# A change to a kernel

A Trainium2 kernel in Tile for eight cores. Each change is traced through the code before it is run; then its result is given, and at the end why.

## The inputs

From the reference program:

~~~python
kernel_name = 'mk_recurrent_d1_jaxref_r8_0072ec'
~~~

The reference program's inputs, by name, type and shape, before any split over the cores:

~~~text
L0_attn_X: bfloat16 [4, 1024, 256]
L0_attn_Wq: bfloat16 [256, 256]
L0_attn_Wk: bfloat16 [256, 256]
L0_attn_Wv: bfloat16 [256, 256]
L0_attn_Wo: bfloat16 [256, 256]
L0_ffn_SU_ug: bfloat16 [256]
L0_ffn_SU_dp: bfloat16 [1024]
L0_ffn_Wscale_ug: bfloat16 [2048]
L0_ffn_Wscale_dp: bfloat16 [256]
L0_ffn_W_up: bfloat16 [1024, 256]
L0_ffn_W_gate: bfloat16 [1024, 256]
L0_ffn_W_down: bfloat16 [256, 1024]
~~~

## The kernel

This version passes the check below. Parts that the changes do not touch are left out, as marked.

~~~python
from contextlib import ExitStack
import ml_dtypes
import numpy as np
import concourse.bass as bass
from concourse import mybir
from concourse.replica_groups import get_dma_mask_from_physical, logical_to_physical_core_id
from concourse.kernels.custom_comms.mesh import tile_mesh_allgather_device
from concourse.libnrt import PhysicalAddress
BF = mybir.dt.bfloat16
F32 = mybir.dt.float32
ACT = mybir.ActivationFunctionType
ALU = mybir.AluOpType
ET = mybir.EngineType
NP_BF = ml_dtypes.bfloat16
T, D, H, DH, INTER = 1024, 256, 16, 16, 1024
KB = 8
NARMS = 128
N_WARM, WARM_FROM = 12, 16
ALL = ("core_a", "core_b", "hbm")
def input_shard_spec():
    return {
        "L0_attn_X": (("core_a", "core_b"), None, None),
        "L0_ffn_W_gate": (ALL, None),
        "L0_ffn_W_up": (ALL, None),
        "L0_ffn_W_down": (ALL, None),
    }
def _consts():
    ident = np.eye(128)
# ... lines 29 to 56 left out
        pos = (np.arange(KB)[:, None] * 128 + tok[None, :]).reshape(-1).astype(np.float32)
# ... lines 58 to 67 left out
LAT = {"PE": 0.2, "ACT": 0.13, "DVE": 0.16, "POOL": 0.17, "NET": 0.0}
CUTS = [(0, 2), (2, 3), (3, 4)]
MODE = 0.11
P = {"wkrel": 4.55, "wv": -9, "k2": 0.04, "w": 1.0, "x2": 2.0, "x3": 4.5, "wo": 5.0, "clr": 8, "f0": 6.0, "fstep": 0.55, "out": [10.5, 11.5, 15.5, 16.5], "fin": [12, 13, 16, 17]}
class Plan:
    def __init__(self, banks):
        self.nodes, self.banks, self.limit = [], banks, {}
    def add(self, eng, dur, pos, fn, deps=(), take=0, tag="m", frees=(), mode=None, rel=0.0):
        n = dict(i=len(self.nodes), eng=eng, dur=dur, pos=pos, fn=fn, deps=[d for d in deps if d is not None], take=take, tag=tag, frees=list(frees), mode=mode, rel=rel, end=None, got=[])
        self.nodes.append(n)
        return n
    def order(self):
        t, free, used = 0.0, list(range(self.banks)), {}
        busy = {}
        mode = None
# ... lines 83 to 149 left out
def kernel(tc, ins, outs):
# ... lines 151 to 165 left out
    ):
        regions.enter_context(tc.manual_schedule(engines={ET.PE, ET.DVE, ET.Activation, ET.Pool}))
        def load(eng, key, p):
            n, cols = ins[key].shape[0] // p, ins[key].shape[1]
            t = cp.tile([p, n, cols], BF, name=key)
            eng.dma_start(out=t[:], in_=ins[key].rearrange("(t p) d -> p t d", p=p))
            return t
        xb = cp.tile([128, KB, D], BF, name="xb")
        xv = x_d[0].rearrange("(k p) d -> p k d", p=128)
        nc.sync.dma_start(out=xb[:, 0:2, :], in_=xv[:, 0:2, :])
        fixed = cp.tile([128, 512], BF, name="fixed")
        nc.scalar.dma_start(out=fixed[:], in_=fixed_d[:, :])
        ident, pad, dup = fixed[:, 0:128], fixed[:, 128:384], fixed[:, 384:512]
# ... lines 179 to 181 left out
        pmt = cp.tile([128, 192], BF, name="pmt")
# ... lines 183 to 185 left out
        cst = cp.tile([128, T], BF, name="cst")
# ... lines 187 to 194 left out
        vec = cp.tile([128, 13], BF, name="vec")
# ... lines 196 to 202 left out
        late = cp.tile([128, 260], BF, name="late")
# ... lines 204 to 206 left out
        xo = cp.tile([128, 4, D], BF, name="xo")
# ... lines 208 to 211 left out
        banks = [pp.tile([128, 512], F32, name=f"bank{i}") for i in range(8)]
        def f32(b, pat, **kw):
            return banks[b][:].rearrange(pat, **kw)
        def bf16(b, pat, **kw):
            return banks[b][:].bitcast(BF)[:, 0:512].rearrange(pat, **kw)
        plan = Plan(8)
        add = plan.add
        warm = cp.tile([128, 512], BF, name="warm")
        nc.vector.memset(warm[:].bitcast(F32), 0.0)
        eps = cp.tile([128, 1], F32, name="eps")
        nc.vector.memset(eps[:], 1e-5)
        std = cp.tile([128, 4], F32, name="std")
        nc.scalar.activation(out=std[:, 3:4], in_=eps[:], func=ACT.Sqrt)
        mhalf = cp.tile([128, 4], F32, name="mhalf")
        nc.vector.memset(mhalf[:], -0.5)
        def keep_warm(bank, n, cols=512):
            for _ in range(n):
                nc.tensor.matmul(banks[bank][:, 0:cols], lhsT=warm[:, 0:128], rhs=warm[:, 0:cols], start=True, stop=True)
        keep_warm(7, 6)
        va = cp.tile([128, KB, H, 32], BF, name="va")
        nc.gpsimd.memset(va[:, 0:2, :, 16:32], 1.0)
        nc.gpsimd.memset(va[:, 2:8, :, 16:32], 1.0)
        vcopy, acopy = nc.vector.tensor_copy, nc.scalar.copy
        PE, AC, DV, PL = "PE", "ACT", "DVE", "POOL"
        DENSE, ROWS, COLS = "dense", "rows", "cols"
        def chain(pos, pe_dur, pe_fn, evac, deps=(), mode=DENSE, rel=0.0):
            a = add(PE, pe_dur, pos, pe_fn, deps, take=1, mode=mode, rel=rel)
            return add(evac[0], evac[1], pos + 0.01, lambda _: evac[2](a["got"][0]), [a], frees=[(a, [0])])
        wqT = cp.tile([128, 2, 512], BF, name="wqT")
        wkT = cp.tile([128, 2, 512], BF, name="wkT")
        wvT = cp.tile([128, 2, 256], BF, name="wvT")
        def prep_qk(pos, w, wt, rel):
            def pe(it):
                def fn(got):
                    for ot in range(2):
                        nc.tensor.matmul(banks[got[0]][:, ot * 256 : ot * 256 + 256], lhsT=w[:, ot, it * 128 : it * 128 + 128], rhs=pad, start=True, stop=True)
                return fn
            return [
                chain(pos + 0.02 * it, 0.3, pe(it), (AC, 0.48, lambda b, it=it: acopy(out=wt[:, it, :], in_=banks[b][:])), rel=rel)
                for it in range(2)
            ]
        def prep_v(pos):
            def pe(got):
                pt = bf16(got[0], "p (i o f) -> p i o f", i=2, o=2)
                for it in range(2):
                    for o in range(2):
                        nc.tensor.transpose(pt[:, it, o, :], wv[:, o, it * 128 : it * 128 + 128], ident)
            return chain(pos, 0.26, pe, (AC, 0.48, lambda b: acopy(out=wvT[:], in_=bf16(b, "p (i f) -> p i f", i=2))), rel=5.9)
        ones = cp.tile([128, 128], BF, name="ones")
        nc.gpsimd.memset(ones[:], 1.0)
        wsq = cp.tile([128, 2, 2, 256], BF, name="wsq")
        wn = cp.tile([128, 2], F32, name="wn")
        fits = cp.tile([128, 1], BF, name="fits")
        tame = cp.tile([128, 1], F32, name="tame")
        shrink = cp.tile([128, 1], F32, name="shrink")
        regrow = cp.tile([128, 1], F32, name="regrow")
        def magnitude(pos):
            def norm_q(_):
                nc.scalar.activation(out=wsq[:, 0], in_=wq[:], func=ACT.Square, accum_out=wn[:, 0:1])
            def norm_k(_):
                nc.vector.scalar_tensor_tensor(out=wsq[:, 1], in0=wk[:], scalar=1.0, in1=wk[:], op0=ALU.mult, op1=ALU.mult, accum_out=wn[:, 1:2])
            def small(_):
                nc.vector.tensor_scalar(out=fits[:], in0=wn[:, 0:1], scalar1=wn[:, 1:2], scalar2=144.0, op0=ALU.mult, op1=ALU.is_le)
            def factor(b):
                nc.vector.tensor_scalar(out=tame[:], in0=banks[b][:, 0:1], scalar1=127.5, scalar2=None, op0=ALU.is_ge)
                nc.vector.tensor_scalar(out=shrink[:], in0=tame[:], scalar1=1.0 - 2.0**-20, scalar2=2.0**-20, op0=ALU.mult, op1=ALU.add)
# ... lines 278 to 283 left out
        st = cp.tile([128, KB, 6], F32, name="st")
        mv = cp.tile([128, KB, 2], F32, name="mv")
        rs = cp.tile([128, KB], F32, name="rs")
        xn = cp.tile([128, KB, D], BF, name="xn")
        xnT = cp.tile([128, 2, KB, 128], BF, name="xnT")
        qp = cp.tile([128, 4, 512], BF, name="qp")
        qT = cp.tile([128, 4, 512], BF, name="qT")
        kT = cp.tile([128, 4, T], BF, name="kT")
        def stats(pos, c, rel):
            def bn(k):
                return lambda _: nc.vector.bn_stats(out=st[:, k, :], in_=xb[:, k, :])
            def fn(_):
                for k in (2 * c, 2 * c + 1):
                    nc.vector.bn_aggr(out=mv[:, k, :], in_=st[:, k, :])
            return add(DV, 0.16, pos, fn, [add(DV, 0.34, pos, bn(k), rel=rel) for k in (2 * c, 2 * c + 1)])
        def pool_rstd(pos, k0, k1, deps):
            def fn(_):
                nc.gpsimd.tensor_scalar(out=rs[:, k0:k1], in0=mv[:, k0:k1, 1], scalar1=1e-5, scalar2=None, op0=ALU.add)
                nc.gpsimd.tensor_tensor(out=rs[:, k0:k1], in0=rs[:, k0:k1], in1=mhalf[:, 0 : k1 - k0], op=ALU.pow)
            return add(PL, 0.6 + 0.19 * (k1 - k0), pos, fn, deps)
        def act_rstd(pos, dep):
            a = add(AC, 0.19, pos, lambda _: nc.scalar.activation(out=std[:, 0:2], in_=mv[:, 0:2, 1], func=ACT.Sqrt, bias=eps[:]), [dep])
            return add(DV, 0.09, pos, lambda _: nc.vector.reciprocal(out=rs[:, 0:2], in_=std[:, 0:2]), [a])
        def normed(pos, c, dep, rel=0.0):
            k0 = 2 * c
            def norm(_):
                for k in range(k0, k0 + 2):
                    nc.vector.tensor_scalar(out=xn[:, k, :], in0=xb[:, k, :], scalar1=mv[:, k, 0:1], scalar2=rs[:, k : k + 1], op0=ALU.subtract, op1=ALU.mult)
            def pe(got):
                pt = bf16(got[0], "p (d k f) -> p d k f", d=2, k=2)
                for k in range(2):
                    for dt in range(2):
                        nc.tensor.transpose(pt[:, dt, k, :], xn[:, k0 + k, dt * 128 : dt * 128 + 128], perm)
            a = add(DV, 0.52, pos, norm, [dep])
            return chain(
                pos, 0.26, pe,
                (DV, 0.33, lambda b: vcopy(out=xnT[:, :, k0 : k0 + 2, :], in_=bf16(b, "p (d k f) -> p d k f", d=2, k=2))), [a], rel=rel,
            )
        def proj(pos, c, x, wq_, wk_, wv_, eng):
            k0, n0 = 2 * c, c * 128
            def q_pe(got):
                ps = f32(got[0], "p (t q) -> p t q", t=4)
                for t in range(4):
                    for it in range(2):
                        nc.tensor.matmul(ps[:, t, :], lhsT=wqT[:, it, t * 128 : t * 128 + 128], rhs=xnT[:, it, k0 : k0 + 2, 0:64], start=it == 0, stop=it == 1)
            def q_rope(b):
                tab = cst[:].rearrange("p (k j) -> p k j", j=128)[:, k0 : k0 + 2, 0:64]
                ps = f32(b, "p (t k j) -> p t k j", t=4, k=2)
                for t in range(0, 4, 2):
                    nc.vector.tensor_tensor(
                        out=qp[:, t : t + 2, n0 : n0 + 128].rearrange("p t (k j) -> p t k j", j=64),
                        in0=ps[:, t : t + 2], in1=tab.unsqueeze(1).broadcast_to([128, 2, 2, 64]), op=ALU.mult,
                    )
            def d_pe(got):
                nc.tensor.matmul(f32(got[0], "p (t q) -> p t q", t=4), lhsT=dup, rhs=qp[:, :, n0 : n0 + 128], start=True, stop=True)
            def k_pe(k):
                def fn(got):
                    ps = f32(got[0], "p (t n) -> p t n", t=4)
                    for t in range(4):
                        for it in range(2):
                            nc.tensor.matmul(ps[:, t, :], lhsT=wkT[:, it, t * 128 : t * 128 + 128], rhs=xnT[:, it, k, :], start=it == 0, stop=it == 1)
                return fn
            def k_rope(k):
                return lambda b: nc.vector.tensor_tensor(
                    out=kT[:, :, k * 128 : k * 128 + 128], in0=f32(b, "p (t n) -> p t n", t=4),
                    in1=cst[:, k * 128 : k * 128 + 128].unsqueeze(1).broadcast_to([128, 4, 128]), op=ALU.mult,
                )
            def v_pe(got):
                ps = f32(got[0], "p (k n) -> p k n", k=2)
                for k in range(2):
                    for it in range(2):
                        nc.tensor.matmul(ps[:, k, :], lhsT=xnT[:, it, k0 + k, :], rhs=wvT[:, it, :], start=it == 0, stop=it == 1)
            def q_fn(out, in_):
                if eng == AC:
                    nc.scalar.activation(out=out, in_=in_, func=ACT.Copy, scale=shrink[:])
                else:
                    nc.vector.tensor_scalar(out=out, in0=in_, scalar1=shrink[:], scalar2=None, op0=ALU.mult)
            cp_fn, cp_t = (acopy, 0.48) if eng == AC else (vcopy, 0.6)
            q = chain(pos, 0.53, q_pe, (DV, 0.68, q_rope), [x] + wq_)
            k_0 = chain(pos + 0.02, 0.53, k_pe(k0), (DV, 0.61, k_rope(k0)), [x] + wk_)
            q = chain(pos + 0.03, 0.26, d_pe, (eng, cp_t, lambda b: q_fn(qT[:, :, n0 : n0 + 128], f32(b, "p (t q) -> p t q", t=4))), [q, fitted])
            k_2 = chain(pos + P["k2"], 0.53, k_pe(k0 + 1), (DV, 0.61, k_rope(k0 + 1)), [x] + wk_)
            v = chain(pos + 0.3, 0.53, v_pe, (eng, cp_t, lambda b: cp_fn(out=va[:, k0 : k0 + 2, :, 0:16], in_=f32(b, "p (k h e) -> p k h e", k=2, e=16))), [x, wv_])
            return (q, k_0, k_2), v
        starts = {}
        nosync = mybir.DependencyInfo(mybir.DependencyClass.NoSync, mybir.DependencyReason.DATA)
        units = []
        for c in range(4):
            order = [2 * c, 2 * c + 1] + list(range(2 * c))
            units += [(c, k, n == 0, n == len(order) - 1) for n, k in enumerate(order)]
        ptiles, acc_node, sum_node = {}, {}, {}
        def attend(n, qk, v, acc_free):
            c, k, first, final = units[n]
            diag = k >= 2 * c
            q0 = 64 if k == 2 * c + 1 else 0
            nq = 128 - q0
            full = q0 == 0
            def scores(got):
                for t in range(4):
                    for r in range(4):
                        nc.tensor.matmul(
                            banks[got[r]][:, t * nq : (t + 1) * nq],
                            lhsT=kT[32 * r : 32 * r + 32, t, k * 128 : k * 128 + 128],
                            rhs=qT[32 * r : 32 * r + 32, t, c * 128 + q0 : c * 128 + 128],
                            start=True, stop=True,
                        )
            sc = add(PE, 0.27 if full else 0.14, n - 1.6, scores, qk, take=4, tag="sc", mode=ROWS)
            ready = []
            for r in range(4):
                def ex(_, r=r):
                    p = wp.tile([128, 4, nq], BF, tag=f"p{nq}", bufs=16 if full else 8, name="p")
                    ptiles[n, r] = p
                    nc.scalar.activation(out=p[:], in_=banks[sc["got"][r]][:, 0 : 4 * nq].rearrange("p (t q) -> p t q", t=4), func=ACT.Exp, scale=0.25)
                e = add(AC, 0.48 if full else 0.265, n + 0.01 * r, ex, [sc], frees=[(sc, [r])])
                if diag:
                    eng = (DV, nc.vector, 0.2) if r % 2 else (PL, nc.gpsimd, 0.63)
                    def mk(_, r=r, eng=eng):
                        d = ptiles[n, r][:, :, 0:64]
                        eng[1].tensor_tensor(out=d, in0=d, in1=mask.unsqueeze(1).broadcast_to([128, 4, 64]), op=ALU.mult)
                    e = add(eng[0], eng[2], n + 0.01 * r, mk, [e])
                ready.append(e)
            def products(s0, s1, acc_of, lhsT, flag):
                def fn(got):
                    if first:
                        acc_of[c] = got[0]
                    acc = f32(acc_of[c], "p (s q) -> p s q", s=4)
                    for s in range(s0, s1):
                        for t in range(4):
                            opens = first and s == 0
                            mm = nc.tensor.matmul(
                                acc[32 * t : 32 * t + 32, s, q0:128], lhsT=lhsT(t, s), rhs=ptiles[n, s][:, t, :],
                                start=opens, stop=final, skip_group_check=True,
                            )
                            if opens:
                                starts[flag, c, t] = mm
                            elif first:
                                tc.add_manual_dep(mm.ins, starts[flag, c, t].ins.name, nosync, reason="start flag first")
                return fn
            def step(pos, s0, s1, acc_of, lhsT, flag, before, more):
                return add(
                    PE, (0.27 if full else 0.14) * (s1 - s0) / 4, pos, products(s0, s1, acc_of, lhsT, flag), ready[s0:s1] + more + ([] if first else before),
                    take=1 if first else 0, tag="acc", mode=COLS,
                )
            value = lambda t, s: va[:, k, 4 * t + s, :]
            if c < 3:
                return [step(n - 0.5, 0, 4, acc_node, value, "v", pvs[n - 1] if n else [], [v] + ([acc_free] if acc_free else []))]
            cuts = CUTS if final else [(0, 4)]
            return [
                m
                for s0, s1 in cuts
                for m in (
                    step(n - 0.51, s0, s1, sum_node, lambda t, s: ones[:, 0:32], "l", pvs[n - 1], []),
                    step(n - 0.5, s0, s1, acc_node, value, "v", pvs[n - 1], [v] + ([acc_free] if acc_free else [])),
                )
            ]
        wop = cp.tile([128, 2, 4, 4, 32], BF, name="wop")
        woT = cp.tile([128, 4, 256], BF, name="woT")
        def wo_prep(pos):
            def padded(_):
                nc.gpsimd.memset(wop[:].rearrange("p o s t e -> p (o s t e)").bitcast(F32), 0.0)
                for o in range(2):
                    nc.gpsimd.tensor_copy(out=wop[:, o, :, :, 0:16], in_=wo[:, o, :].rearrange("p (t s e) -> p s t e", s=4, e=16))
            a = add(PL, 1.15, pos, padded, rel=10.3)
            def pe(s):
                def fn(got):
                    pt = bf16(got[0], "p (j o f) -> p j o f", j=2, o=2)
                    for j in range(2):
                        for o in range(2):
                            nc.tensor.transpose(pt[:, j, o, :], wop[:, o, s + j, :, :].rearrange("p t e -> p (t e)"), ident)
                return fn
            return [
                chain(pos + 0.5, 0.26, pe(s), (DV, 0.33, lambda b, s=s: vcopy(out=woT[:, s : s + 2, :], in_=bf16(b, "p (j f) -> p j f", j=2))), [a])
                for s in (0, 2)
            ]
        lsum = cp.tile([128, 3, 16], F32, name="lsum")
        sane = cp.tile([128, 48], F32, name="sane")
        sane3 = cp.tile([128, 512], F32, name="sane3")
        count = cp.tile([128, 2], F32, name="count")
        count16 = cp.tile([128, 1], BF, name="count16")
        flag = cp.tile([128, 2], BF, name="flag")
        flags = cp.tile([128, 8, 2], BF, name="flags")
        verdict = cp.tile([128, 1], mybir.dt.int32, name="verdict")
        def check(pos, sums, last):
            def in_range(_):
                flat = lsum[:].rearrange("p c h -> p (c h)")
                nc.vector.tensor_scalar(out=sane[:], in0=flat, scalar1=tame[:], scalar2=1e-30, op0=ALU.mult, op1=ALU.is_ge)
                nc.vector.scalar_tensor_tensor(out=sane[:], in0=flat, scalar=1e30, in1=sane[:], op0=ALU.is_le, op1=ALU.mult, accum_out=count[:, 0:1])
            def last_in_range(_):
                flat = rsum[:].rearrange("p s q -> p (s q)")
                nc.vector.tensor_scalar(out=sane3[:], in0=flat, scalar1=1e-30, scalar2=None, op0=ALU.is_ge)
                nc.vector.scalar_tensor_tensor(out=sane3[:], in0=flat, scalar=1e30, in1=sane3[:], op0=ALU.is_le, op1=ALU.mult, accum_out=count[:, 1:2])
                nc.vector.tensor_scalar(out=count16[:], in0=count[:, 0:1], scalar1=count[:, 1:2], scalar2=559.5, op0=ALU.add, op1=ALU.is_ge)
            a = add(DV, 0.4, pos - 5, in_range, sums)
            a = add(DV, 1.2, pos, last_in_range, [a, last])
            b = chain(
                pos, 0.06, lambda got: nc.tensor.matmul(banks[got[0]][:, 0:1], lhsT=ones[:], rhs=count16[:], start=True, stop=True),
                (DV, 0.1, lambda b: nc.vector.tensor_scalar(out=flag[:], in0=banks[b][:, 0:1].broadcast_to([128, 2]), scalar1=127.5, scalar2=None, op0=ALU.is_lt)), [a],
            )
            return add(PL, 0.2, pos, lambda _: sender[0].remote_dma_broadcast_einops(flags[:], flag[:], remote_sem=sender[0].sems[4], repeat="R p f -> S p R f"), [b, opened])
        res = [cp.tile([128, D], BF, name=f"res{c}") for c in range(4)]
        sums = []
        def out_rows(pos, c, hs, parts, wo_, gate):
            sg = wp.tile([128, D], F32, tag="sg", bufs=4, name="sg")
            def s_pe(s0, s1):
                def fn(_):
                    for s in range(s0, s1):
                        nc.tensor.matmul(banks[sp["got"][0]][:, 0:256], lhsT=hTs[c][:, s, :], rhs=woT[:, s, :], start=s == 0, stop=s == 3)
                return fn
            sp = last = add(PE, 0.13 * (parts[0][1] - parts[0][0]), pos + 0.04, s_pe(*parts[0]), [hs[0], gate] + wo_, take=1, mode=DENSE)
            for h, (s0, s1) in zip(hs[1:], parts[1:]):
                last = add(PE, 0.13 * (s1 - s0), pos + 0.04, s_pe(s0, s1), [h, last], mode=DENSE)
            o = add(DV, 0.34, pos + 0.05, lambda _: nc.vector.tensor_tensor(out=sg[:], in0=banks[sp["got"][0]][:, 0:256], in1=g[:, c, :], op=ALU.mult), [last], frees=[(sp, [0])])
            o = add(DV, 0.34, pos + 0.05, lambda _: nc.vector.scalar_tensor_tensor(out=res[c][:], in0=sg[:], scalar=0.5, in1=xo[:, c, :], op0=ALU.mult, op1=ALU.add), [o])
            return add(PL, 2.5, pos + 0.05, lambda _: send(c, res[c]), [o, opened])
        hTs = {}
        def finish(pos, c, last_pv, wo_, gate):
            ob = wp.tile([128, 4, 128], BF, tag="ob", bufs=4, name="ob")
            rec = wp.tile([128, 16], BF, tag="rec", bufs=4, name="rec")
            rl = wp.tile([128, 4, 4, 32], BF, tag="rl", bufs=4, name="rl")
            hT = hTs[c] = wp.tile([128, 4, 128], BF, tag="hT", bufs=4, name="hT")
            first_pv = [n for n in range(len(units)) if units[n][0] == c and units[n][2]][0]
            copied = add(DV, 0.6, pos - 5, lambda _: vcopy(out=ob[:], in_=f32(acc_node[c], "p (s q) -> p s q", s=4)), last_pv, frees=[(pvs[first_pv][0], [0])])
            def l_pe(got):
                for s in range(4):
                    nc.tensor.matmul(banks[got[0]][:, 4 * s : 4 * s + 4], lhsT=ob[:, s, :], rhs=pick, start=True, stop=True)
            def l_out(b):
                with nc.allow_low_precision(reason="rounded like the product"):
                    nc.vector.reciprocal(out=rec[:], in_=banks[b][:, 0:16])
                vcopy(out=rl[:], in_=rec[:].rearrange("p (s t) -> p s t", s=4).unsqueeze(3).broadcast_to([128, 4, 4, 32]))
            lp = add(PE, 0.1, pos, l_pe, [copied], take=1, mode=DENSE)
            b = add(DV, 0.63, pos, lambda _: l_out(lp["got"][0]), [lp])
            sums.append(add(DV, 0.09, pos + 0.03, lambda _: vcopy(out=lsum[:, c, :], in_=banks[lp["got"][0]][:, 0:16]), [b], frees=[(lp, [0])]))
            def r_pe(got):
                for s in range(4):
                    nc.tensor.matmul(banks[got[0]][:, s * 128 : s * 128 + 128], lhsT=rl[:, s].rearrange("p t j -> p (t j)"), rhs=ident, start=True, stop=True)
            def h_out(b):
                nc.vector.tensor_tensor(out=hT[:], in0=ob[:], in1=f32(b, "p (s q) -> p s q", s=4), op=ALU.mult)
            h = chain(pos + 0.02, 0.26, r_pe, (DV, 0.61, h_out), [b])
            return out_rows(pos, c, [h], [(0, 4)], wo_, gate)
        rsum = cp.tile([128, 4, 128], F32, name="rsum")
        def finish_last(pos, c, last_pv, wo_, gate):
            hT = hTs[c] = wp.tile([128, 4, 128], BF, tag="hT", bufs=4, name="hT")
            hs, after = [], []
            for j, (s0, s1) in enumerate(CUTS):
                lv, pv = last_pv[2 * j : 2 * j + 2]
                def rec(_, s0=s0, s1=s1):
                    nc.vector.reciprocal(out=rsum[:, s0:s1], in_=f32(sum_node[c], "p (s q) -> p s q", s=4)[:, s0:s1])
                def h_out(_, s0=s0, s1=s1):
                    nc.vector.tensor_tensor(out=hT[:, s0:s1], in0=f32(acc_node[c], "p (s q) -> p s q", s=4)[:, s0:s1], in1=rsum[:, s0:s1], op=ALU.mult)
                after = [add(DV, 0.06 + 0.135 * (s1 - s0), pos, rec, [lv] + after)]
                hs.append(add(DV, 0.06 + 0.135 * (s1 - s0), pos, h_out, [pv] + after))
                after = [hs[-1]]
            return out_rows(pos, c, hs, CUTS, wo_, gate)
        vf = cp.tile([128, 13], F32, name="vf")
        dgu = cp.tile([128, 2, 128], BF, name="dgu")
        dws = cp.tile([32, 32], BF, name="dws")
        t1 = cp.tile([128, 2, 2, 128], BF, name="t1")
        mine = cp.tile([128, 768], BF, name="mine")
        every = cp.tile([128, 8, 768], BF, name="every")
        bt = [cp.tile([128, 8, 32], F32, name=f"bt{i}") for i in range(3)]
        b3 = cp.tile([128, 8, 32], BF, name="b3")
        def ffn_weights(pos):
            def vec1(_):
                nc.gpsimd.tensor_copy(out=vf[0:32, 2:3], in_=vec[0:32, 2:3])
                nc.gpsimd.tensor_scalar(out=dws[:], in0=ident[0:32, 0:32], scalar1=vf[0:32, 2:3], scalar2=None, op0=ALU.mult)
            def vec2(_):
                nc.gpsimd.tensor_copy(out=vf[:, 0:2], in_=vec[:, 0:2])
                for u in range(2):
                    nc.gpsimd.tensor_scalar(out=dgu[:, u, :], in0=ident, scalar1=vf[:, 1 - u : 2 - u], scalar2=None, op0=ALU.mult)
                nc.gpsimd.tensor_copy(out=vf[:, 3:5], in_=vec[:, 3:5])
                nc.gpsimd.tensor_scalar(out=vf[:, 5:13], in0=vec[:, 5:13], scalar1=0.25, scalar2=None, op0=ALU.mult)
            v1 = add(PL, 0.5, pos, vec1, rel=8.4)
            v2 = add(PL, 1.7, pos + 0.01, vec2, rel=9.6)
            def d1_pe(got):
                for j in range(8):
                    nc.tensor.matmul(banks[got[0]][:, j * 32 : j * 32 + 32], lhsT=wd[:, 0, j * 128 : j * 128 + 128], rhs=dws[:], start=True, stop=True)
            def fly(_):
                for s in range(3):
                    w = 1 << s
                    a = bt[s][:].rearrange("p (n two w) f -> p n two (w f)", two=2, w=w)
                    b = (bt[s + 1] if s < 2 else b3)[:].rearrange("p (n two w) f -> p n two (w f)", two=2, w=w)
                    nc.gpsimd.tensor_tensor(out=b[:, :, 0], in0=a[:, :, 0], in1=a[:, :, 1], op=ALU.add)
                    nc.gpsimd.tensor_tensor(out=b[:, :, 1], in0=a[:, :, 0], in1=a[:, :, 1], op=ALU.subtract)
            d = chain(pos, 0.25, d1_pe, (DV, 0.33, lambda b: vcopy(out=bt[0][:], in_=banks[b][:, 0:256].rearrange("p (j f) -> p j f", f=32))), [v1])
            d = add(PL, 2.7, pos + 0.02, fly, [d])
            d = chain(
                pos + 0.5, 0.12, lambda got: nc.tensor.matmul(banks[got[0]][:, 0:256], lhsT=hpos, rhs=b3[:].rearrange("p j f -> p (j f)"), start=True, stop=True),
                (DV, 0.35, lambda b: nc.vector.tensor_tensor(
                    out=mine[:, 512:768].rearrange("p (j f) -> p j f", f=32), in0=banks[b][:, 0:256].rearrange("p (j f) -> p j f", f=32),
                    in1=vf[:, 5:13].unsqueeze(2).broadcast_to([128, 8, 32]), op=ALU.mult)),
                [d, v2],
            )
            def g1_pe(got):
                pg = f32(got[0], "p (u i f) -> p u i f", u=2, i=2)
                for u, w in enumerate((wg, wu)):
                    for it in range(2):
                        nc.tensor.matmul(pg[:, u, it, :], lhsT=w[:, 0, it * 128 : it * 128 + 128], rhs=dgu[:, u, :], start=True, stop=True)
            def g2_pe(got):
                ph = f32(got[0], "p (o u f) -> p o u f", o=2, u=2)
                for o in range(2):
                    nc.tensor.matmul(ph[:, o], lhsT=hpos, rhs=t1[:, :, 0, :], start=True, stop=False)
                    nc.tensor.matmul(ph[:, o], lhsT=hneg if o else hpos, rhs=t1[:, :, 1, :], start=False, stop=True)
            def g2_out(b):
                ph = f32(b, "p (o u f) -> p o u f", o=2, u=2)
                mg = mine[:, 0:512].rearrange("p (u o f) -> p u o f", u=2, o=2)
                for o in range(2):
                    nc.vector.tensor_scalar(out=mg[:, :, o, :], in0=ph[:, o], scalar1=vf[:, 3 + o : 4 + o], scalar2=None, op0=ALU.mult)
            u = chain(pos + 0.1, 0.26, g1_pe, (DV, 0.6, lambda b: vcopy(out=t1[:], in_=f32(b, "p (u i f) -> p u i f", u=2, i=2))), [v2])
            u = chain(pos + 0.2, 0.53, g2_pe, (DV, 0.8, g2_out), [u, v2])
            held = []
            def cast(_):
                with tc.collective(replica_groups=groups, shared_outs=[every[:]], sems=1) as cc:
                    cc.remote_dma_broadcast_einops(every[:], mine[:], remote_sem=cc.sems[0], repeat="R p f -> S p R f")
                    held.append((cc, cc.sems[0]))
            def wait(_):
                held[0][0].wait_inc(held[0][1], 16, acquire=[every[:]])
            b = add(PL, 0.3, pos + 0.5, cast, [d, u])
            net = add("NET", 6.5, 0, None, [b])
            return add(PL, 0.05, pos + 0.5, wait, [net]), b
        aT = cp.tile([128, 8, 512], BF, name="aT")
        def ffn(pos, i, hf, deps):
            def pe(got):
                ps = f32(got[0], "p (u n) -> p u n", u=2)
                for u in range(2):
                    for it in range(2):
                        nc.tensor.matmul(
                            ps[:, u, :], lhsT=every[:, i, 256 * u + it * 128 : 256 * u + it * 128 + 128],
                            rhs=xnT[:, it, 4 * hf : 4 * hf + 4, 0:64], start=it == 0, stop=it == 1,
                        )
            th = wp.tile([128, 256], F32, tag="th", bufs=3, name="th")
            gl = wp.tile([128, 256], F32, tag="gl", bufs=3, name="gl")
            a = add(PE, 0.53, pos, pe, deps, take=1, mode=DENSE)
            b = add(AC, 0.265, -1, lambda _: nc.scalar.activation(out=th[:], in_=banks[a["got"][0]][:, 0:256], func=ACT.Tanh, scale=0.5), [a])
            def out(_):
                bk = banks[a["got"][0]]
                nc.vector.scalar_tensor_tensor(out=gl[:], in0=th[:], scalar=1.0, in1=bk[:, 0:256], op0=ALU.add, op1=ALU.mult)
                nc.vector.tensor_tensor(out=aT[:, i, 256 * hf : 256 * hf + 256], in0=gl[:], in1=bk[:, 256:512], op=ALU.mult)
            return add(DV, 0.8, -1, out, [b], frees=[(a, [0])])
        g = cp.tile([128, 4, D], F32, name="g")
        def ffn_out(pos, c, deps):
            def pe(got):
                ps = banks[got[0]][:, 0:256].rearrange("p (r f) -> p r f", f=32)
                for i in range(8):
                    nc.tensor.matmul(ps, lhsT=aT[:, i, c * 128 : c * 128 + 128], rhs=every[:, :, 512 + 32 * i : 544 + 32 * i], start=i == 0, stop=i == 7)
            th = wp.tile([128, D], F32, tag="th2", bufs=4, name="th2")
            a = add(PE, 1.05, pos, pe, deps, take=1, mode=DENSE)
            b = add(AC, 0.265, -1, lambda _: nc.scalar.activation(out=th[:], in_=banks[a["got"][0]][:, 0:256], func=ACT.Tanh, scale=0.5), [a])
            return add(DV, 0.34, -1, lambda _: nc.vector.scalar_tensor_tensor(out=g[:, c, :], in0=th[:], scalar=1.0, in1=banks[a["got"][0]][:, 0:256], op0=ALU.add, op1=ALU.mult), [b], frees=[(a, [0])])
        rcv = [cp.tile([128, 8, D], BF, name=f"rcv{c}") for c in range(4)]
        sender = []
        def send(c, res):
            cc = sender[0]
            for arm in tc.SwitchCoreId([ET.Pool], n=NARMS):
                rank = arm.logical % 8
                root = PhysicalAddress.from_phys(logical_to_physical_core_id(arm.logical - rank, arm.node_id_4))
                mask_ = get_dma_mask_from_physical(arm.pa.phys, root.phys)
                if rank == 0:
                    nc.gpsimd.tensor_copy(out=rcv[c][:, 0, :], in_=res[:])
                    cc.wait_entry_barrier(synchronizes=[rcv[c][:]])
                    n = 0
                    for r in range(1, 8):
                        src = logical_to_physical_core_id(arm.logical + r, arm.node_id_4)
                        n += bin(get_dma_mask_from_physical(src, root.phys)).count("1")
                    cc.wait_inc(cc.sems[c], n, acquire=[rcv[c][:]])
                else:
                    cc.remote_dma(
                        out_ap=rcv[c][:, rank, :], in_ap=res[:], pid=root.pnc, routing_id=root.rid,
                        dma_engine_mask=mask_, remote_sem=cc.sems[c],
                    )
            nc.sync.dma_start(
                out=out_d[:, c * 256 : (c + 1) * 256, :].rearrange("b (p r) d -> p b (r d)", r=2),
                in_=rcv[c][:].rearrange("p (b r) d -> p b (r d)", r=2),
            )
        every_res = cp.tile([128, 8, 4, D], BF, name="every_res")
        my_res = cp.tile([128, 4, D], BF, name="my_res")
        band = cp.tile([128, 14 * 128], BF, name="band")
        sm = cp.tile([128, T], F32, name="sm")
        pm = cp.tile([128, T], BF, name="pm")
        pT = cp.tile([128, KB, 128], BF, name="pT")
        top = cp.tile([128, 1], F32, name="top")
        inv = cp.tile([128, 1], F32, name="inv")
        hp = cp.tile([128, 4, 4, 32], BF, name="hp")
        hpT = cp.tile([128, 4, 128], BF, name="hpT")
        sr = cp.tile([128, D], F32, name="sr")
        qc = cp.tile([128, 4, 128], BF, name="qc")
        def redo():
            with tc.If(nc.values_load(verdict[0:1, 0:1], min_val=0, max_val=1) > 0):
                nc.sync.dma_start(out=band[:], in_=band_d[bass.ds(par, 1), :, :].rearrange("o p f -> (o p) f"))
                nc.vector.memset(hp[:], 0.0)
                nc.vector.tensor_scalar(out=regrow[:], in0=tame[:], scalar1=1.0 - 2.0**20, scalar2=2.0**20, op0=ALU.mult, op1=ALU.add)
                with tc.For_i(0, 4) as c:
                    nc.vector.tensor_scalar(out=qc[:], in0=qT[:, :, bass.ds(c * 128, 128)], scalar1=regrow[:], scalar2=None, op0=ALU.mult)
                    for t in range(4):
                        for r in range(4):
                            rows = slice(32 * r, 32 * r + 32)
                            for hf in range(2):
                                half = slice(512 * hf, 512 * hf + 512)
                                nc.tensor.matmul(banks[hf][:], lhsT=qc[rows, t, :], rhs=kT[rows, t, half], start=True, stop=True)
                                nc.vector.tensor_tensor(out=sm[:, half], in0=banks[hf][:], in1=band[:, bass.ds(768 + 512 * hf - c * 256, 512)], op=ALU.add)
                            nc.vector.tensor_reduce(out=top[:], in_=sm[:], axis=mybir.AxisListType.X, op=ALU.max)
                            nc.vector.tensor_scalar(out=top[:], in0=top[:], scalar1=-0.25, scalar2=None, op0=ALU.mult)
                            nc.scalar.activation(out=pm[:], in_=sm[:], func=ACT.Exp, scale=0.25, bias=top[:])
                            tp = banks[2][:].bitcast(BF).rearrange("p (k q) -> p k q", k=KB)
                            for k in range(KB):
                                nc.tensor.transpose(tp[:, k, :], pm[:, k * 128 : k * 128 + 128], ident)
                            vcopy(out=pT[:], in_=tp)
                            for k in range(KB):
                                nc.tensor.matmul(banks[3][:, 0:17], lhsT=pT[:, k, :], rhs=va[:, k, 4 * t + r, 0:17], start=k == 0, stop=k == KB - 1)
                            nc.vector.reciprocal(out=inv[:], in_=banks[3][:, 16:17])
                            nc.vector.tensor_scalar(out=hp[:, r, t, 0:16], in0=banks[3][:, 0:16], scalar1=inv[:], scalar2=None, op0=ALU.mult)
                    th = bf16(4, "p (s q) -> p s q", s=4)
                    for s in range(4):
                        nc.tensor.transpose(th[:, s, :], hp[:, s].rearrange("p t e -> p (t e)"), ident)
                    vcopy(out=hpT[:], in_=th)
                    for s in range(4):
                        nc.tensor.matmul(banks[5][:, 0:256], lhsT=hpT[:, s, :], rhs=woT[:, s, :], start=s == 0, stop=s == 3)
                    nc.vector.tensor_tensor(out=sr[:], in0=banks[5][:, 0:256], in1=g[:, bass.ds(c, 1), :].rearrange("p o d -> p (o d)"), op=ALU.mult)
                    nc.vector.scalar_tensor_tensor(
                        out=my_res[:, bass.ds(c, 1), :].rearrange("p o d -> p (o d)"), in0=sr[:], scalar=0.5,
                        in1=xo[:, bass.ds(c, 1), :].rearrange("p o d -> p (o d)"), op0=ALU.mult, op1=ALU.add,
                    )
                tile_mesh_allgather_device(
                    tc, every_res[:].rearrange("p r c d -> p r (c d)"), my_res[:].rearrange("p c d -> p (c d)"), "R p f -> S p R f", replica_groups=groups,
                )
                for c in range(4):
                    for b in range(4):
                        nc.sync.dma_start(out=out_d[b, c * 256 : (c + 1) * 256, :].rearrange("(p r) d -> p r d", r=2), in_=every_res[:, 2 * b : 2 * b + 2, c, :])
        closing = []
        def open_sends(_):
            cm = tc.collective(replica_groups=groups, shared_outs=[r[:] for r in rcv] + [flags[:]], sems=5)
            sender.append(cm.__enter__())
            closing.append(cm)
        plan.limit = {"m": 3}
        fitted = magnitude(-19.9)
        s0 = stats(-20, 0, 2.4)
        r0 = act_rstd(-20, s0)
        wq_ = prep_qk(-19, wq, wqT, 3.4)
        wk_ = prep_qk(-18, wk, wkT, P["wkrel"])
        table = add(AC, 1.37, -17.5, lambda _: nc.scalar.activation(out=warm[:, 0:1], in_=eps[:], func=ACT.Exp), [r0] + wk_ + wq_)
        x0 = normed(-20, 0, r0, rel=4.0)
        wv_ = prep_v(P["wv"])
        s1 = stats(-12, 1, 5.4)
        r1 = pool_rstd(-12, 2, 4, [s1])
        qk, vv, xs = {}, {}, {}
        qk[0], vv[0] = proj(-16, 0, x0, wq_, wk_, wv_, AC)
        xs[0] = x0
        xs[1] = normed(-10, 1, r1)
        qk[1], vv[1] = proj(-8, 1, xs[1], wq_, wk_, wv_, AC)
        s2 = stats(-6, 2, 6.7)
        s3 = stats(-5, 3, 6.7)
        r2 = pool_rstd(-6, 4, 8, [s2, s3])
        every_, cast_ = ffn_weights(P["w"])
        xs[2] = normed(P["x2"], 2, r2)
        qk[2], vv[2] = proj(P["x2"] + 0.5, 2, xs[2], wq_, wk_, wv_, DV)
        xs[3] = normed(P["x3"], 3, r2)
        qk[3], vv[3] = proj(P["x3"] + 0.5, 3, xs[3], wq_, wk_, wv_, DV)
        wo_ = wo_prep(P["wo"])
        clear = [add(PL, 0.9, P["clr"] + c, lambda _, c=c: nc.gpsimd.memset(rcv[c][:].bitcast(F32), 0.0), rel=12.5) for c in range(4)]
        opened = add(PL, 0.1, P["clr"] + 4, open_sends, clear + [every_])
        up = {0: [], 1: []}
        pos = P["f0"]
        for hf in range(2):
            for i in range(8):
                up[hf].append(ffn(pos, i, hf, [every_, xs[0], xs[1]] if hf == 0 else [every_, xs[2], xs[3]]))
                pos += P["fstep"]
        gate = {}
        for c in range(4):
            gate[c] = ffn_out(P["out"][c], c, up[c // 2])
        pvs, freed = {}, None
        for n, (c, k, first, final) in enumerate(units):
            pvs[n] = attend(n, [qk[c][0], qk[k // 2][1 + k % 2]], vv[c] if k >= 2 * c else vv[k // 2], freed if first else None)
            if final:
                sent = (finish if c < 3 else finish_last)(P["fin"][c], c, pvs[n], wo_, gate[c])
                freed = [m for m in plan.nodes if m["frees"] and m["frees"][0][0] is pvs[[q for q in range(len(units)) if units[q][0] == c][0]][0]]
                freed = freed[0] if freed else None
        check(P["fin"][3] + 1, sums, sent)
        for n in range(N_WARM):
            w = add(PE, 0.22, 30, lambda got: keep_warm(got[0], 1), pvs[WARM_FROM + n // 3][:1], take=1, mode=DENSE)
            w["frees"].append((w, [0]))
        for n in plan.order():
            if n["fn"]:
                n["fn"](n["got"])
        cc = sender[0]
        cc.wait_inc(cc.sems[4], 16, acquire=[flags[:]])
        closing[0].__exit__(None, None, None)
        nc.vector.tensor_reduce(out=count[0:1, 0:1], in_=flags[0:1].rearrange("p r f -> p (r f)"), axis=mybir.AxisListType.X, op=ALU.max)
        vcopy(out=verdict[0:1, :], in_=count[0:1, 0:1])
        regions.close()
        redo()
~~~

## The check

Each version is built for the chip and then run in the instruction-level simulator with its race detector on. The run must end, and the outputs must be finite and agree with the reference within bounds. A version can fail by a data race, a semaphore race, a deadlock, NaN or inf, wrong values, a read of memory that it has not written, or a refusal by the build. The simulator fills memory that was never written with NaN and refuses most reads of bytes that still belong to an earlier tile. Tile gives a tile its slot at its first write; tiles of one tag take their slots in the order in which the code first writes them, while other ready work may be reordered; a deadlock over slots is found when the kernel is built. The race detector takes semaphore waits and drains, with what follows from them, as order. Queue order serves between TensorE's matmuls and transposes, except in the row-tile case below; on another engine it does not order a compute instruction's write after an earlier compute instruction's read, whatever the distance. It also counts as data races, when nothing orders them, two engines on one PSUM bank and 32-partition quadrant, reads included; two matmuls from different row tiles of one tiling mode into one bank and quadrant; and two Pool instructions in which different Q7 cores both read or both write the same 16 partitions, the cores being counted from each operand's start partition. A wait on an engine's compute instruction covers its earlier compute instructions. Most reads of SBUF or PSUM bytes last written under another tensor's name are refused, padding included.

## Change 1, to the kernel above

~~~diff
--- before.py
+++ after.py
@@ -419,6 +419,22 @@
                             elif first:
                                 tc.add_manual_dep(mm.ins, starts[flag, c, t].ins.name, nosync, reason="start flag first")
                 return fn
+            def sums_pe(s0, s1):
+                def fn(got):
+                    if first:
+                        sum_node[c] = got[0]
+                    for s in range(s0, s1):
+                        for t in range(4):
+                            opens = first and s == 0 and t == 0
+                            mm = nc.tensor.matmul(
+                                banks[sum_node[c]][q0:128, 4 * s + t : 4 * s + t + 1], lhsT=ptiles[n, s][:, t, :], rhs=ones[:, 0:1],
+                                start=opens, stop=final, skip_group_check=True,
+                            )
+                            if opens:
+                                starts["l", c] = mm
+                            elif first:
+                                tc.add_manual_dep(mm.ins, starts["l", c].ins.name, nosync, reason="start flag first")
+                return fn
             def step(pos, s0, s1, acc_of, lhsT, flag, before, more):
                 return add(
                     PE, (0.27 if full else 0.14) * (s1 - s0) / 4, pos, products(s0, s1, acc_of, lhsT, flag), ready[s0:s1] + more + ([] if first else before),
@@ -432,7 +448,9 @@
                 m
                 for s0, s1 in cuts
                 for m in (
-                    step(n - 0.51, s0, s1, sum_node, lambda t, s: ones[:, 0:32], "l", pvs[n - 1], []),
+                    add(
+                        PE, 0.09 * (s1 - s0), n - 0.51, sums_pe(s0, s1), ready[s0:s1] + ([] if first else pvs[n - 1]), take=1 if first else 0, tag="acc", mode=DENSE,
+                    ),
                     step(n - 0.5, s0, s1, acc_node, value, "v", pvs[n - 1], [v] + ([acc_free] if acc_free else [])),
                 )
             ]
@@ -455,29 +473,22 @@
                 chain(pos + 0.5, 0.26, pe(s), (DV, 0.33, lambda b, s=s: vcopy(out=woT[:, s : s + 2, :], in_=bf16(b, "p (j f) -> p j f", j=2))), [a])
                 for s in (0, 2)
             ]
-        lsum = cp.tile([128, 3, 16], F32, name="lsum")
-        sane = cp.tile([128, 48], F32, name="sane")
-        sane3 = cp.tile([128, 512], F32, name="sane3")
-        count = cp.tile([128, 2], F32, name="count")
+        sane = cp.tile([128, 64], F32, name="sane")
+        count = cp.tile([128, 1], F32, name="count")
         count16 = cp.tile([128, 1], BF, name="count16")
         flag = cp.tile([128, 2], BF, name="flag")
         flags = cp.tile([128, 8, 2], BF, name="flags")
         verdict = cp.tile([128, 1], mybir.dt.int32, name="verdict")
         def check(pos, sums, last):
             def in_range(_):
-                flat = lsum[:].rearrange("p c h -> p (c h)")
+                flat = recs[:].rearrange("p c h -> p (c h)")
                 nc.vector.tensor_scalar(out=sane[:], in0=flat, scalar1=tame[:], scalar2=1e-30, op0=ALU.mult, op1=ALU.is_ge)
-                nc.vector.scalar_tensor_tensor(out=sane[:], in0=flat, scalar=1e30, in1=sane[:], op0=ALU.is_le, op1=ALU.mult, accum_out=count[:, 0:1])
-            def last_in_range(_):
-                flat = rsum[:].rearrange("p s q -> p (s q)")
-                nc.vector.tensor_scalar(out=sane3[:], in0=flat, scalar1=1e-30, scalar2=None, op0=ALU.is_ge)
-                nc.vector.scalar_tensor_tensor(out=sane3[:], in0=flat, scalar=1e30, in1=sane3[:], op0=ALU.is_le, op1=ALU.mult, accum_out=count[:, 1:2])
-                nc.vector.tensor_scalar(out=count16[:], in0=count[:, 0:1], scalar1=count[:, 1:2], scalar2=559.5, op0=ALU.add, op1=ALU.is_ge)
-            a = add(DV, 0.4, pos - 5, in_range, sums)
-            a = add(DV, 1.2, pos, last_in_range, [a, last])
+                nc.vector.scalar_tensor_tensor(out=sane[:], in0=flat, scalar=1e30, in1=sane[:], op0=ALU.is_le, op1=ALU.mult, accum_out=count[:])
+                vcopy(out=count16[:], in_=count[:])
+            a = add(DV, 0.6, pos, in_range, sums + [last])
             b = chain(
                 pos, 0.06, lambda got: nc.tensor.matmul(banks[got[0]][:, 0:1], lhsT=ones[:], rhs=count16[:], start=True, stop=True),
-                (DV, 0.1, lambda b: nc.vector.tensor_scalar(out=flag[:], in0=banks[b][:, 0:1].broadcast_to([128, 2]), scalar1=127.5, scalar2=None, op0=ALU.is_lt)), [a],
+                (DV, 0.1, lambda b: nc.vector.tensor_scalar(out=flag[:], in0=banks[b][:, 0:1].broadcast_to([128, 2]), scalar1=8191.5, scalar2=None, op0=ALU.is_lt)), [a],
             )
             return add(PL, 0.2, pos, lambda _: sender[0].remote_dma_broadcast_einops(flags[:], flag[:], remote_sem=sender[0].sems[4], repeat="R p f -> S p R f"), [b, opened])
         res = [cp.tile([128, D], BF, name=f"res{c}") for c in range(4)]
@@ -494,45 +505,49 @@
                 last = add(PE, 0.13 * (s1 - s0), pos + 0.04, s_pe(s0, s1), [h, last], mode=DENSE)
             o = add(DV, 0.34, pos + 0.05, lambda _: nc.vector.tensor_tensor(out=sg[:], in0=banks[sp["got"][0]][:, 0:256], in1=g[:, c, :], op=ALU.mult), [last], frees=[(sp, [0])])
             o = add(DV, 0.34, pos + 0.05, lambda _: nc.vector.scalar_tensor_tensor(out=res[c][:], in0=sg[:], scalar=0.5, in1=xo[:, c, :], op0=ALU.mult, op1=ALU.add), [o])
-            return add(PL, 2.5, pos + 0.05, lambda _: send(c, res[c]), [o, opened])
+            add(PL, 2.5, pos + 0.05, lambda _: send(c, res[c]), [o, opened])
+            return o
         hTs = {}
+        recs = cp.tile([128, 4, 16], BF, name="recs")
+        def invert(c, b, s0, s1):
+            with nc.allow_low_precision(reason="rounded like the product"):
+                nc.vector.reciprocal(out=recs[:, c, 4 * s0 : 4 * s1], in_=banks[b][:, 4 * s0 : 4 * s1])
+        def spread(c, b, s0, s1):
+            for s in range(s0, s1):
+                nc.tensor.matmul(
+                    banks[b][:, s * 128 : s * 128 + 128], lhsT=recs[:, c, 4 * s : 4 * s + 4].unsqueeze(2).broadcast_to([128, 4, 32]), rhs=ident, start=True, stop=True,
+                )
         def finish(pos, c, last_pv, wo_, gate):
             ob = wp.tile([128, 4, 128], BF, tag="ob", bufs=4, name="ob")
-            rec = wp.tile([128, 16], BF, tag="rec", bufs=4, name="rec")
-            rl = wp.tile([128, 4, 4, 32], BF, tag="rl", bufs=4, name="rl")
             hT = hTs[c] = wp.tile([128, 4, 128], BF, tag="hT", bufs=4, name="hT")
             first_pv = [n for n in range(len(units)) if units[n][0] == c and units[n][2]][0]
             copied = add(DV, 0.6, pos - 5, lambda _: vcopy(out=ob[:], in_=f32(acc_node[c], "p (s q) -> p s q", s=4)), last_pv, frees=[(pvs[first_pv][0], [0])])
             def l_pe(got):
                 for s in range(4):
                     nc.tensor.matmul(banks[got[0]][:, 4 * s : 4 * s + 4], lhsT=ob[:, s, :], rhs=pick, start=True, stop=True)
-            def l_out(b):
-                with nc.allow_low_precision(reason="rounded like the product"):
-                    nc.vector.reciprocal(out=rec[:], in_=banks[b][:, 0:16])
-                vcopy(out=rl[:], in_=rec[:].rearrange("p (s t) -> p s t", s=4).unsqueeze(3).broadcast_to([128, 4, 4, 32]))
-            lp = add(PE, 0.1, pos, l_pe, [copied], take=1, mode=DENSE)
-            b = add(DV, 0.63, pos, lambda _: l_out(lp["got"][0]), [lp])
-            sums.append(add(DV, 0.09, pos + 0.03, lambda _: vcopy(out=lsum[:, c, :], in_=banks[lp["got"][0]][:, 0:16]), [b], frees=[(lp, [0])]))
-            def r_pe(got):
-                for s in range(4):
-                    nc.tensor.matmul(banks[got[0]][:, s * 128 : s * 128 + 128], lhsT=rl[:, s].rearrange("p t j -> p (t j)"), rhs=ident, start=True, stop=True)
             def h_out(b):
                 nc.vector.tensor_tensor(out=hT[:], in0=ob[:], in1=f32(b, "p (s q) -> p s q", s=4), op=ALU.mult)
-            h = chain(pos + 0.02, 0.26, r_pe, (DV, 0.61, h_out), [b])
+            b = chain(pos, 0.1, l_pe, (DV, 0.17, lambda b: invert(c, b, 0, 4)), [copied])
+            sums.append(b)
+            h = chain(pos + 0.02, 0.26, lambda got: spread(c, got[0], 0, 4), (DV, 0.61, h_out), [b])
             return out_rows(pos, c, [h], [(0, 4)], wo_, gate)
-        rsum = cp.tile([128, 4, 128], F32, name="rsum")
         def finish_last(pos, c, last_pv, wo_, gate):
+            ob = wp.tile([128, 4, 128], BF, tag="ob", bufs=4, name="ob")
             hT = hTs[c] = wp.tile([128, 4, 128], BF, tag="hT", bufs=4, name="hT")
-            hs, after = [], []
+            hs, room = [], None
             for j, (s0, s1) in enumerate(CUTS):
                 lv, pv = last_pv[2 * j : 2 * j + 2]
-                def rec(_, s0=s0, s1=s1):
-                    nc.vector.reciprocal(out=rsum[:, s0:s1], in_=f32(sum_node[c], "p (s q) -> p s q", s=4)[:, s0:s1])
+                n = s1 - s0
+                def copied(_, s0=s0, s1=s1, fn=acopy if s1 == 4 else vcopy):
+                    fn(out=ob[:, s0:s1], in_=f32(acc_node[c], "p (s q) -> p s q", s=4)[:, s0:s1])
                 def h_out(_, s0=s0, s1=s1):
-                    nc.vector.tensor_tensor(out=hT[:, s0:s1], in0=f32(acc_node[c], "p (s q) -> p s q", s=4)[:, s0:s1], in1=rsum[:, s0:s1], op=ALU.mult)
-                after = [add(DV, 0.06 + 0.135 * (s1 - s0), pos, rec, [lv] + after)]
-                hs.append(add(DV, 0.06 + 0.135 * (s1 - s0), pos, h_out, [pv] + after))
-                after = [hs[-1]]
+                    nc.vector.tensor_tensor(out=hT[:, s0:s1], in0=ob[:, s0:s1], in1=f32(room["got"][0], "p (s q) -> p s q", s=4)[:, s0:s1], op=ALU.mult)
+                i = add(DV, 0.07 + 0.025 * n, pos, lambda _, s0=s0, s1=s1: invert(c, sum_node[c], s0, s1), [lv])
+                o = add(AC if s1 == 4 else DV, 0.06 + 0.135 * n, pos + 0.01, copied, [pv])
+                r = add(PE, 0.065 * n, pos + 0.02, lambda _, s0=s0, s1=s1: spread(c, room["got"][0], s0, s1), [i], take=1 if room is None else 0, mode=DENSE)
+                room = room or r
+                hs.append(add(DV, 0.06 + 0.135 * n, pos + 0.03, h_out, [o, r]))
+                sums.append(i)
             return out_rows(pos, c, hs, CUTS, wo_, gate)
         vf = cp.tile([128, 13], F32, name="vf")
         dgu = cp.tile([128, 2, 128], BF, name="dgu")
@@ -722,7 +737,7 @@
         table = add(AC, 1.37, -17.5, lambda _: nc.scalar.activation(out=warm[:, 0:1], in_=eps[:], func=ACT.Exp), [r0] + wk_ + wq_)
         x0 = normed(-20, 0, r0, rel=4.0)
         wv_ = prep_v(P["wv"])
-        s1 = stats(-12, 1, 5.4)
+        s1 = stats(-12, 1, 5.75)
         r1 = pool_rstd(-12, 2, 4, [s1])
         qk, vv, xs = {}, {}, {}
         qk[0], vv[0] = proj(-16, 0, x0, wq_, wk_, wv_, AC)
~~~

### Trace

**Step 1. Hunks.**
- `sums_pe` is new: TensorE writes `banks[sum_node[c]][q0:128, 4*s+t]`, with `starts["l", c]` as its key.
- Row sums for c = 3 use it in place of `ones[:, 0:32]` column tiles.
- `check` uses `recs`, `sane` [128,64], `count` [128,1] and limit 8191.5. `lsum`, `sane3` and `last_in_range` go.
- `out_rows` returns `o` instead of the Pool send.
- `recs` [128,4,16] BF, `invert` and `spread` are new. `finish` loses tags `rec` and `rl`.
- `finish_last` uses a tag `ob` tile, a bank `room`, an ACT copy, and appends to `sums`. `rsum` goes.
- `stats` release 5.4 becomes 5.75.

**Step 2. Shape and accumulation in `sums_pe`.** For c = 3, `order` is 6, 7, 0, 1, 2, 3, 4, 5. The first unit, k = 6, has q0 = 0 and nq = 128. `lhsT=ptiles[n, s][:, t, :]` is [128 keys, 128 queries] and `rhs=ones[:, 0:1]`, so the output is [128, 1] at column 4s+t.

Could the single start flag lose other columns? It is set at s = 0, t = 0, column 0. By the Trainium skill's PSUM page it clears the bits of the bank in every quadrant the output writes, here all four. Columns 1 to 15 then find clear bits and overwrite. `tc.add_manual_dep(mm.ins, starts["l", c].ins.name, ...)` keeps the opener first.

Second unit, k = 7: q0 = 64, nq = 64, so the output is partitions 64:128, whole quadrants, at a legal column-tile start. Bits there are set, so it adds. A middle unit (k = 2) and the last (k = 5) are full. The last is cut into s 0:2, 2:3 and 3:4, covering columns 0:8, 8:12 and 12:16. Every column is written once per unit, with K = 128, so no two row tiles meet in that bank. The sum is over keys, which is the softmax denominator.

**Step 3. Sum bank read in mid-group.** `invert(c, sum_node[c], s0, s1)` reads columns 0:8 on VectorE while TensorE still has columns 8:16 of that bank to write. Is this a bank conflict? Every bank is one Tile tile, and Tile serializes any pair of accesses by two engines to the same bank of one tensor. The read therefore waits for the products emitted before it, and later products wait for it. Such a read does not disturb the bits, since only TensorE changes them.

**Step 4. `invert` and `recs`.** The input is fp32 PSUM and the output bf16 SBUF, inside `allow_low_precision`. For c < 3, `l_pe` fills [128, 16] with `pick`, then `invert(c, b, 0, 4)` writes all 16. For c = 3, three calls write 0:8, 8:12 and 12:16. All 64 columns are written under the name `recs`.

**Step 5. `spread`.** `lhsT` is `recs[:, c, 4*s:4*s+4]` broadcast to [128,4,32]: steps 1 and 0, 128 stationary columns. With `rhs=ident`, output row 32t+j, column q is `recs[q, c, 4s+t]`. This equals what `rl` held, and matches the layout of `ob`.

Is a zero step legal in the stationary operand? The partition step is still one row, and the skill's TensorE page gives a column-step range of -1,023 to 1,024 for fast weight load, which contains 0. The skill does not otherwise say whether a two-dimension stationary pattern is accepted by the builder, so some doubt stays here. Each s uses `start=True` on its own 128 columns, and nothing accumulates across them, so clearing the bits does no harm.

**Step 6. `finish_last` operands.** `ob` is the fourth `ob` tile, with bufs=4, so no slot needs reuse. Cuts 0:2 and 2:3 are copied by VectorE, 3:4 by ScalarE; both may read PSUM. Reads of one accumulator bank by two engines would collide, but Tile's same-bank rule covers this pair too. `h_out` has one PSUM input (`room`) and one SBUF input, so VectorE's limit of one PSUM tensor holds. The closures bind s0, s1 and `fn` by default, while `room` is read late, after it is set. The local `n` is not captured by any of them.

**Step 7. `room` and its bank.** The first `r` has `take=1`, tag "m"; the other two take 0 and use `room["got"][0]`. Nothing frees it. Limit "m" is 3, so two remain for `sp`, the check chain and the warm matmuls. `sp` is freed by `o`, the check follows `o`, and each warm node frees itself. Of 8 banks, `acc`, the sums and `room` hold 3; all scores of the last unit precede `room`. No starvation follows from the counts.

Could the second `r` be issued before the first? It depends only on its own `i`, not on `room`. That would need the first to lack a bank while the second is ready. The picking rule in `order` is left out, so this cannot be closed. In the printed positions both have the same pos, and the first's `i` hangs on the earlier cut, so the natural order is first, second, third. Tile would still order the accesses in any event; only bank reuse could be wrong.

**Step 8. `check`.** `flat` is 64 wide, as is `sane`. Each healthy row gives count 64, exact in bf16; `ones` times `count16` gives 128 × 64 = 8192, and 8192 < 8191.5 is false, so flag = 0. A single bad entry gives 8191, below the limit. `tame` = 0 gives 0 ≥ 1e-30 false, so the flag is raised. An infinite reciprocal fails `is_le` 1e30. `count[0:1, 0:1]` in the tail still fits the one-column tile. `sums` holds 3 + 3 nodes before `check` is called.

**Step 9. `out_rows` returning `o`.** The flag broadcast no longer depends on send 3. Both run on Pool. If it went first, it would do so on all cores, with its own `sems[4]`; the send's `wait_inc` is on `sems[c]`. The final `wait_inc(sems[4], 16)` and `__exit__` stay after the whole plan. `res` is written before the send by `[o, opened]`. No cycle appears.

**Step 10. Removed blocks.** `lsum` used to free the `lp` bank; now `chain` frees it after `invert`. No printed line still names `rsum`, `lsum`, `rec` as a tag, or `sane3`. `redo` uses none of them. The release value only steers ordering.

**Step 11. Weighing.** No certain fault was found. The riskiest new access is the sum bank being accumulated with one start flag and read in mid-group; step 2's manual dependency and Tile's same-bank serialization close it. Remaining doubts are the broadcast stationary operand at build and the unlinked `room` followers. The forecast is a pass.

Verdict before the run: it passes the check (chance of passing: 75 in 100).

### Result

The version was refused by the build.

~~~text
AssertionError: matmul: the stationary operand (lhsT) lowers to [[64, 128], [1, 4], [0, 32]], which must be a [K, M] pattern with exactly one free dimension (got 3 dims including the partition dim); slice or rearrange lhsT so its free dims merge (the compiler back end: "RHS AP can only have one free dimension")
~~~

## Trying a fix

The message rejects the `lhsT` that the change wrote in `spread`. `recs` has rows of 4 × 16 = 64 elements, hence [64, 128] for the partitions; `recs[:, c, 4 * s : 4 * s + 4]` gives [1, 4] and `unsqueeze(2).broadcast_to([128, 4, 32])` adds [0, 32]. Steps 1 and 0 cannot merge, so two free dimensions remain where one is allowed. Step 5 of the trace left this as a doubt. The removed `rl` held the 32 copies in memory and merged to 128 columns. A repair must store them again. `invert` is the one place that serves both `finish` and `finish_last`, so it can fill a new `rl` from `recs` for its own columns. The other new stationary operands, `ptiles[n, s][:, t, :]` in `sums_pe` and `ones[:]` in `check`, have one free dimension.

~~~diff
--- before.py
+++ after.py
@@ -510,11 +510,13 @@
         hTs = {}
         recs = cp.tile([128, 4, 16], BF, name="recs")
+        rl = cp.tile([128, 4, 16, 32], BF, name="rl")
         def invert(c, b, s0, s1):
             with nc.allow_low_precision(reason="rounded like the product"):
                 nc.vector.reciprocal(out=recs[:, c, 4 * s0 : 4 * s1], in_=banks[b][:, 4 * s0 : 4 * s1])
+            vcopy(out=rl[:, c, 4 * s0 : 4 * s1, :], in_=recs[:, c, 4 * s0 : 4 * s1].unsqueeze(2).broadcast_to([128, 4 * (s1 - s0), 32]))
         def spread(c, b, s0, s1):
             for s in range(s0, s1):
                 nc.tensor.matmul(
-                    banks[b][:, s * 128 : s * 128 + 128], lhsT=recs[:, c, 4 * s : 4 * s + 4].unsqueeze(2).broadcast_to([128, 4, 32]), rhs=ident, start=True, stop=True,
+                    banks[b][:, s * 128 : s * 128 + 128], lhsT=rl[:, c, 4 * s : 4 * s + 4, :].rearrange("p t j -> p (t j)"), rhs=ident, start=True, stop=True,
                 )
         def finish(pos, c, last_pv, wo_, gate):
~~~

`rl` is contiguous over its last two dimensions, so the operand merges to 128 columns with step 1, and each cut reads only columns that its own `invert` wrote. The tile takes 4 × 16 × 32 × 2 = 4096 bytes per partition, as much as the four removed `rl` buffers. The build stopped before the sum bank, `room` and the new check could be tested, so a second fault may still show there; a pass is the likelier outcome. Chance of passing: 80 in 100.

The patched version passed the check.

The run confirms that a stored `rl` cures the fault, with no order beyond the data's own; the patched version was not run on a chip. It gives up the direct broadcast from `recs` and adds a VectorE copy to each `invert`, while the planned durations 0.17 and `0.07 + 0.025 * n` stay. "`invert` is the one place that serves both" is false: `finish` and `finish_last` both call `spread` too. "A repair must store them again" says more than the message does: it asks for one free dimension, and one matmul per `t`, whose stationary operand repeats a single column of `recs` 32 times, would also have one. The stationary `ones[:]` in `check` is not new: the line stood there before the change.

## Why change 1 failed

The rule that decides the case comes from the message: a matmul's stationary operand, outside the DoubleRow modes, is a [K, M] pattern with exactly one free dimension. Two free dimensions, each of more than one element, merge only if the outer step equals the inner step times the inner count. For the broadcast view that product is 0 × 32 = 0, and the outer step is 1. Before the change, the copy into `rl` protected these lines: there 32 = 1 × 32.

On a chip. The build refuses this version, so no program exists and nothing reaches a chip.

The trace in hindsight. Step 5 reached the operand, asked the right question, then left it open: "some doubt stays here". It took the column-step range of fast weight load as support for the zero step. That range concerns a single step between columns and does not settle whether two free dimensions are accepted. It had written the steps, 1 and 0; trying to merge them would have shown two dimensions left. The printed code hinted at the rule: `rl` was copied out in full and then flattened.

Step 11 named the sum bank the riskiest access, kept the stationary operand as a remaining doubt, and forecast a pass. The patched version keeps the sum bank as the change wrote it, and passes.

Step 7 says that nothing frees `room`. No printed node names it in `frees`, and the patched version passes with it so. Its open question on the order of the `r` nodes met no fault there either.

To carry over. When a change writes or alters a stationary operand outside the DoubleRow modes, by a slice, a rearrangement or a broadcast view, write out its [step, count] pairs and check that the free dimensions merge into one; that each step is legal by itself is not enough.
